# A change to a kernel

A Trainium2 kernel in raw Bass. Each change is traced through the code before it is run; then its result is given, and at the end why.

## The inputs

From the reference program:

~~~python
kernel_name = 'mk_recurrent_d1_jaxref_r4_88aa77'
~~~

The reference program's inputs, by name, type and shape:

~~~text
L0_attn_x_bld: float32 [4, 1024, 256]
L0_attn_Wq: float32 [256, 16, 64]
L0_attn_Wkv_down: float32 [256, 64]
L0_attn_Wk_up: float32 [64, 16, 64]
L0_attn_Wv_up: float32 [64, 16, 64]
L0_attn_Wout: float32 [16, 64, 256]
L0_ffn_wqkv: float32 [2, 256, 1536]
L0_ffn_q_scale: float32 [2, 64]
L0_ffn_k_scale: float32 [2, 64]
L0_ffn_wo: float32 [2, 512, 256]
L0_ffn_ln_g: float32 [2, 256]
L0_ffn_ln_b: float32 [2, 256]
L0_ffn_w1: float32 [2, 256, 1364]
L0_ffn_b1: float32 [2, 1364]
L0_ffn_w2: float32 [2, 682, 256]
L0_ffn_b2: float32 [2, 256]
~~~

## The kernel

This version passes the check below. Parts that the changes do not touch are left out, as marked.

~~~python
from contextlib import ExitStack
import itertools
import numpy as np
import concourse.bass as bass
from concourse import mybir
F32 = mybir.dt.float32
F32R = mybir.dt.float32r
ALU = mybir.AluOpType
ACT = mybir.ActivationFunctionType
AX_X = mybir.AxisListType.X
AX_XY = mybir.AxisListType.XY
P = 128
B, N, D = 4, 1024, 256
KD = D // P
NT = N // P
CH = 512
NC = N // CH
SB = 4
QN = SB * NC
# ... lines 20 to 22 left out
Z = B * NZ
TC = CH // P
DH = 64
LH = 8
LP = LH // 2
INNER = LH * DH
# ... lines 29 to 36 stand in the diff
NEG = -1e30
BIG = 3e38
SLOTS = 5
SQ = 32
def rows_of(j):
    return HW if j < HT - 1 else HREM
def rotary_tables():
    f = np.float32
    half = np.arange(0, DH, 2, dtype=f)
    inv = (f(1.0) / np.power(f(10000.0), half / f(DH))).astype(f)
# ... lines 47 to 54 left out
def semaphores(nc, ctx, prefix, names):
    return {n: ctx.enter_context(nc.semaphore(prefix + n)) for n in names.split()}
def clear(nc, sems):
    with nc.Block() as block:
        @block.gpsimd
        def _(pool):
            for sem in sems.values():
                pool.sem_clear(sem)
def forget(pool, sems):
    for sem in sems.values():
        pool.sem_clear(sem)
def three(pe, out, pairs, start=True, stop=True):
    last, n = None, len(pairs)
    for i, (wh, wl, xh, xl) in enumerate(pairs):
        pe.matmul(out, wh, xh, start=start and i == 0, stop=False)
        pe.matmul(out, wh, xl, start=False, stop=False)
        last = pe.matmul(out, wl, xh, start=False, stop=stop and i == n - 1)
    return last
# ... lines 73 to 84 left out
def stage_front(nc, x, A, G, xnorm, turns, kept, ident, eps, small, wqkv, ps):
    (wqkv_d, q_scale, k_scale, wo, ln_g, ln_b, w1, b1, w2, b2, rot) = A
# ... lines 87 to 89 left out
    b1c, mask = small["b1"], small["mask"]
    H2, HD_, HALF = DH // 2, GH * DH, 3 * INNER // 2
    with ExitStack() as ctx:
# ... lines 93 to 97 left out
        over, last = ({n: sem for n, sem in s.items() if (n in late) == some} for some in (False, True))
# ... lines 99 to 107 left out
        st = sb("f_st", [P, 2 * KD, HALF])
# ... lines 109 to 118 left out
        with nc.Block() as block:
            @block.sync
            def _(sp):
                def tokens(b):
                    sp.dma_start(xtok[:, b, :, :], x[b].rearrange("(t p) d -> p t d", p=P)).then_inc(s[f"x_in{b}"], 16)
                def projection(k):
                    for i in range(2):
                        sp.dma_start(st[:, 2 * k + i, :], wqkv_d[0, k * P:(k + 1) * P, i * HALF:(i + 1) * HALF]
                                     ).then_inc(s[f"w_in{2 * k + i}"], 16)
                tokens(0)
                for l in range(DEPTH):
                    for i, src in enumerate((q_scale, k_scale)):
                        sp.dma_start(qsc[:, l, i, :], src[l].partition_broadcast(P)).then_inc(s["rot_in"], 16)
                sp.dma_start(raw[:, :, :, :], rot).then_inc(s["rot_in"], 16)
                for dst, src in ((wq_s[:, :, :], Wq.rearrange("(k p) h d -> p k (h d)", p=P)),
# ... lines 134 to 136 left out
                    sp.dma_start(dst, src).then_inc(s["g_in"], 16)
# ... lines 138 to 143 left out
                sp.dma_start(turns[0].rearrange("t p f -> p t f"), tab[:, 0, :, :, :].rearrange("p t s d -> p t (s d)")
                             ).then_inc(s["turns0"], 16)
                with nc.allow_non_contiguous_dma(reason="bias columns"):
                    for l in range(DEPTH):
# ... lines 148 to 154 stand in the diff
                        sp.dma_start(dst[:, :, :], src.rearrange("l (k p) -> p l k", p=P)).then_inc(s["load"], 16)
                for b in range(B):
                    sp.wait_ge(s["copied"], NB * (b + 1))
                    sp.dma_start(xnorm[b], xT[:, b, :, :]).then_inc(s[f"xn_out{b}"], 16)
# ... lines 159 to 171 left out
            def _(dve):
# ... lines 173 to 179 left out
                def norms(b):
# ... lines 181 to 183 left out
                    for t in range(NT):
                        dve.tensor_scalar(xtok[:, b, t, :], xtok[:, b, t, :], mv[:, b, t, 0:1], rstd[:, b, t:t + 1],
                                          ALU.subtract, ALU.mult).then_inc(s["xn"], 1)
                def weights(k):
                    for n in (2 * k, 2 * k + 1):
                        cols = slice(n % 2 * HALF, (n % 2 + 1) * HALF)
                        dve.wait_ge(s[f"w_in{n}"], 16)
                        dve.tensor_copy(Wq_hi[:, k, cols], st[:, n, :]).then_inc(s["whi"], 1)
                        dve.wait_ge(s["whi"], n + 1)
                        dve.tensor_tensor(Wq_lo[:, k, cols], st[:, n, :], Wq_hi[:, k, cols], ALU.subtract
                                          ).then_inc(s["wlo"], 1)
# ... lines 195 to 206 left out
                dve.wait_ge(s["wlo"], 4)
            @block.gpsimd
            def _(pool):
# ... lines 210 to 226 left out
                pool.wait_ge(s["copied"], NB * B)
                forget(pool, over)
            @block.tensor
            def _(pe):
                def tokens(b):
                    for kt in range(KD):
                        for c in range(NC):
                            if b:
                                pe.wait_ge(s["copied"], NB * (b - 1) + kt * NC + c + 1)
# ... lines 236 to 281 left out
            def _(act):
                def deviations(b):
                    act.wait_ge(s["moments"], NT * (b + 1))
                    act.activation(dev[:, b, :], mv[:, b, :, 1], ACT.Sqrt, bias=eps[:, :]).then_inc(s["dev"], 1)
# ... lines 286 to 299 left out
                def queries():
                    for k in range(KD):
                        for a in range(2):
                            i = 2 * k + a
                            act.wait_ge(s["g"], i + 1)
                            act.activation(gq_s[:, k, :].rearrange("p (j a n) -> p j a n", j=GP, a=2)[:, :, a, :],
                                           ps[:, 4 + i, :].rearrange("p (j n) -> p j n", j=GP), ACT.Copy,
                                           scale=DH ** -0.5).then_inc(s["g_out"], 1)
# ... lines 308 to 325 left out
class Flow:
    PIECES, FIRST = 12, 4
    TILES = ("load", "split", "proj", "norm", "val", "turn", "scores", "share", "scale", "blocks", "move", "weigh", "divide")
    DUE = {
# ... lines 330 to 333 left out
        "pe": {
            "proj": -3.66, "val": -3.55, "turn": -2.22, "scores": (-1.88, -1.86), "weigh": 0.45, "wo": 4.61,
            "mean": 5.08, "var": 5.31, "centre": 5.44, "up": (5.8, 5.92, 6.16, 6.59, 6.6, 7.04),
            "down": (6.61, 7.05, 7.37, 7.82, 7.87, 8.09)},
        "act": {
            "split": -3.96, "proj": -3.23, "norm": -2.43, "val": -2.47, "turn": -1.76, "divide": 1.05, "mean": 5.63,
            "var": 5.68, "centre": 5.89, "up": (6.24, 6.53, 6.74, 6.99, 7.05, 7.38),
            "gate": (6.43, 6.63, 7.04, 7.18, 7.73, 8.04), "scores": (-1.28, -1.05)},
        "dve": {
# ... lines 343 to 351 stand in the diff
             "weigh": (1, "dve", "divide"), "wo": (2, "dve", "wo"), "mean": (1, "dve", "mean"),
             "var": (1, "act", "var"), "centre": (1, "dve", "centre"), "up": (2, "dve", "up"), "down": (2, "dve", "out")}
    def __init__(self):
        self.T, self.Q = DEPTH * B * NT, DEPTH * B * NC
        self.program = {engine: self.events(engine) for engine in self.DUE}
        self.place()
    def due(self, engine, event):
        kind, n = event[0], event[1]
        at = self.DUE[engine][kind]
        if kind == "bring":
            return at[n - self.FIRST] + (0 if n < self.PIECES else self.T // DEPTH)
# ... lines 363 to 365 left out
    def events(self, engine):
        found = []
        for kind, at in self.DUE[engine].items():
            if kind == "bring":
                some = [(kind, n) for n in range(self.FIRST, DEPTH * self.PIECES)]
            else:
                some = [(kind, n) for n in range(self.T if kind in self.TILES else self.Q)]
                if isinstance(at, tuple):
                    some = [e + (i,) for e in some for i in range(len(at))]
# ... lines 375 to 377 left out
        free, last, keep = [-99.0] * 8, [None] * 8, {}
        self.bank, self.before = {}, {}
# ... lines 380 to 394 left out
def layers(nc, hold, ahead, A, small, wqkv_parts, turns, xnorm, mid, state, ident, ones, eps, ps):
    (wqkv, q_scale, k_scale, wo, ln_g, ln_b, w1, b1, w2, b2, rot) = A
    b1c, b2c, lg, lb, mask = (small[n] for n in ("b1", "b2", "lg", "lb", "mask"))
    flow = Flow()
    T, Q, PIECES, FIRST = flow.T, flow.Q, flow.PIECES, flow.FIRST
    H2, NV, NA, NP, HALF = DH // 2, 5, 3, 2, 3 * INNER // 2
    NB, MOVED = P // SQ, 16 * (P // SQ) ** 2
    with ExitStack() as ctx:
# ... lines 403 to 409 stand in the diff
        xt = sb("l_xt", [P, 2, KD, P])
        tab = sb("l_tab", [P, 2, 2, 2, DH])
        xh, xl = two("l_x", [P, 2, KD, P])
        t1 = sb("l_t1", [P, 2, 2, INNER])
# ... lines 414 to 419 left out
        Kh, Kl = two("l_qk", [P, 5, LP, P])
# ... lines 421 to 424 left out
        PP = sb("l_pp", [P, NP, 4, 2 * P])
        BT = sb("l_bt", [P, NB, 2, 4, 2, SQ])
# ... lines 427 to 435 left out
        rs = sb("l_rs", [P, 2, TC])
        hh, hl = two("l_h", [P, KD, CH])
        ah, al = two("l_act", [P, NA, CH])
        hcen = u
# ... lines 440 to 446 stand in the diff
        slots = lambda g: slice(2, 5, 2) if g % 3 == 2 else slice(2 + g % 3, g % 3 + 4)
        both = lambda g: slice(g % 2, 3 + g % 3, 2 + g % 3 - g % 2)
        own = lambda g: 0 if g % 3 == 0 or leads(g) else 1
# ... lines 450 to 454 left out
        def piece(n):
            l, p, at = n // PIECES, n % PIECES, n % 2
            if p < 4:
                k, c = p // 2, slice(p % 2 * HALF, (p % 2 + 1) * HALF)
                return wqkv[l, k * P:(k + 1) * P, c], st[:, at, :], Wq_hi[:, k, c], Wq_lo[:, k, c]
            if p < 6:
                k = 2 * (p - 4)
                view = st[:, at, 0:2 * D].rearrange("p (k n) -> p k n", k=2)
                return (wo[l, k * P:(k + 2) * P].rearrange("(k p) n -> p k n", p=P), view, Wo_hi[:, k:k + 2, :],
                        Wo_lo[:, k:k + 2, :])
            if p >= 10:
# ... lines 466 to 484 stand in the diff
                "var": lambda q: ("ve", q + 1), "centre": lambda q: ("hn", KD * (q + 1)),
                "up": lambda q, j: ("u", HT * q + j + 1), "down": lambda q, j: ("y", KD * (q + 1))}
        with nc.Block() as block:
            @block.sync
            def _(sp):
                def load(g):
                    l, b, t = place_of(g)
                    src = (xnorm, mid)[l][b]
# ... lines 493 to 495 left out
                    if l:
                        sp.wait_ge(s["out"], 16 * ((g - B * NT) // TC + 1))
                    first = 1 if t == 0 else 0
                    sp.dma_start(xt[:, g % 2, 0, :], src[:, 0, t * P:(t + 1) * P]).then_inc(s[f"x_in{g % 2}"], 16)
                    sp.dma_start(xt[:, g % 2, 1, first:P], src[:, 1, t * P - 1 + first:(t + 1) * P - 1]
                                 ).then_inc(s[f"x_in{g % 2}"], 16)
                    sp.dma_start(tab[:, g % 2, :, :, :].rearrange("p i c d -> p (i c d)"), turns[l, t]
                                 ).then_inc(s[f"tab_in{g % 2}"], 16)
                def bring(n):
                    if n >= FIRST + 2:
# ... lines 506 to 516 stand in the diff
                    l, c = q // (B * NC), q % NC
                    if q:
                        sp.wait_ge(s["out"], 16 * q)
                    src = (xnorm, mid)[l][q % (B * NC) // NC]
                    sp.dma_start(xw[:, :, 1:CH + 1], src[:, :, c * CH:(c + 1) * CH]).then_inc(s["xw_in"], 16)
                def move(g):
                    sp.wait_ge(s["blocks"], 2 * (g + 1))
# ... lines 524 to 534 left out
                def bring_ahead():
                    sp.wait_ge(s["qk"], T)
                    sp.wait_ge(s["vp"], T)
                    for dst, src, landing in ahead:
                        sp.dma_start(dst, src).then_inc(landing, 16)
# ... lines 540 to 554 left out
            def _(pe):
                def proj(g, bank):
                    if g == B * NT:
                        pe.wait_ge(s["wlo"], cut(PIECES + 3))
# ... lines 559 to 564 left out
                def val(g, bank):
                    cols = slice(2 * INNER, 3 * INNER)
                    if g == B * NT:
                        pe.wait_ge(s["wlo"], cut(PIECES + 3))
# ... lines 569 to 578 left out
                def scores(g, h, bank):
                    pe.wait_ge(s["qklo"], g + 1)
                    for jj in range(2):
                        j = 2 * h + jj
                        for i, (q_, k_) in enumerate(((Kh, Kh), (Kh, Kl), (Kl, Kh))):
                            for a in range(2):
                                rows = slice(64 * a, 64 * a + 64)
# ... lines 586 to 607 left out
                def project(q, bank):
                    pe.wait_ge(s["clo"], TC * (q + 1))
                    if q % (B * NC) == 0:
                        pe.wait_ge(s["wlo"], cut(PIECES * (q // (B * NC)) + 5))
# ... lines 612 to 621 left out
                def var(q, bank):
# ... lines 623 to 627 left out
                    last.then_inc(s["var"], 1)
                def centre(q, bank):
                    pe.wait_ge(s["rs"], q + 1)
                    for t in range(TC):
                        last = pe.transpose(ps[:, bank, t * P:(t + 1) * P], rs[:, q % 2, t:t + 1].to_broadcast([P, P]),
# ... lines 633 to 656 stand in the diff
                        sem, value = done[before[0]](*before[1:])
                        pe.wait_ge(s[sem], value)
                    if e[0] == "proj":
                        proj(e[1], flow.bank[e])
# ... lines 661 to 681 left out
            def _(act):
                act.preload_act_table_set("natural_log_exp_and_others")
                def split(g):
# ... lines 685 to 713 left out
                def exps(g, h, bank):
                    i, n = 2 * g + h, width(g)
                    if i >= NP:
                        act.wait_ge(s["blocks"], i - NP + 1)
                    if g >= 2:
                        act.wait_ge(s["rl"], i - 3)
                    for a in range(2):
                        for jj in range(2):
                            at = 2 * a + jj
                            act.wait_ge(s["mx"], 4 * i + 2 * a + 2)
                            act.activation(PP[:, i % NP, at, 0:n], ps[:, bank + a, jj * 2 * P:jj * 2 * P + n], ACT.Exp,
                                           bias=mx[:, g % 2, h, at:at + 1], scale=-1.0, accum_out=sm[:, g % 2, h, at:at + 1]
                                           ).then_inc(s["ex"], 1)
                def divide(g, bank):
# ... lines 728 to 732 left out
                def square(q):
                    act.wait_ge(s["hc"], q + 1)
                    if q:
                        act.wait_ge(s["var"], q)
                    act.activation(lsq[:, :, :], hcen[:, :, :], ACT.Square).then_inc(s["hsq"], 1)
                def deviate(q, bank):
                    act.wait_ge(s["var"], q + 1)
                    if q:
                        act.wait_ge(s["rs"], q)
                    act.activation(ve[:, :], ps[:, bank, 0:TC], ACT.Identity, bias=eps[:, :]).then_inc(s["ve"], 1)
                    act.wait_ge(s["ve"], q + 1)
                    act.activation(vl[:, :], ve[:, :], ACT.Ln).then_inc(s["vl"], 1)
                    act.wait_ge(s["vl"], q + 1)
# ... lines 746 to 752 stand in the diff
                                       ).then_inc(s["hhi"], 1)
                def up(q, j, bank):
# ... lines 755 to 762 stand in the diff
                def gate(q, j):
                    n, mj = HT * q + j, rows_of(j)
                    act.wait_ge(s["u"], n + 1)
                    if n >= NA:
                        act.wait_ge(s["dn"], n - NA + 1)
                    act.activation(ah[0:mj, j % NA, :], u[0:mj, j % 2, :], ACT.Copy).then_inc(s["uhi"], 1)
                for e in flow.program["act"]:
                    if e[0] == "split":
                        split(e[1])
# ... lines 772 to 791 left out
                    elif e[0] == "gate":
                        gate(e[1], e[2])
            @block.vector
            def _(dve):
                def bring(n):
                    l, p = n // PIECES, n % PIECES
# ... lines 798 to 804 stand in the diff
                    for i, (src, hi, lo) in enumerate(split_parts(n)):
                        before = cut(n - 1) + i
                        dve.tensor_copy(hi, src).then_inc(s["whi"], 1)
                        dve.wait_ge(s["whi"], before + 1)
                        dve.tensor_tensor(lo, src, hi, ALU.subtract).then_inc(s["wlo"], 1)
                def rot(g, bank):
# ... lines 811 to 813 left out
                    dve.tensor_reduce(ssq[:, g % 2, :], t1[:, g % 2, :, :].rearrange("p i (h d) -> p (i h) d", d=DH), AX_X,
# ... lines 815 to 848 left out
                def share(g, h):
# ... lines 850 to 854 left out
                def blocks(g, h):
                    i, n = 2 * g + h, width(g)
                    dve.wait_ge(s["scaled"], i + 1)
                    if i == 0:
                        dve.wait_ge(s["blank"], 1)
                    if g:
                        dve.wait_ge(s[f"pt{(g - 1) % 2}"], MOVED * ((g + 1) // 2))
                    dve.transpose(BT[:, :, h, :, 0:n // P, :].rearrange("p j a r q -> p a r j q"),
                                  PP[:, i % NP, :, 0:n].rearrange("p a (r j q) -> p a r j q", j=NB, q=SQ)
                                  ).then_inc(s["blocks"], 1)
                def divide(g, bank):
                    dve.wait_ge(s["chi"], g + 1)
                    cols = slice(g % TC * P, (g % TC + 1) * P)
                    dve.tensor_tensor(cl[:, :, cols], ps[:, bank, :].rearrange("p (j q) -> p j q", j=LP), ch[:, :, cols],
                                      ALU.subtract).then_inc(s["clo"], 1)
                def residual(q, bank):
                    dve.wait_ge(s["xw_in"], 16 * (q + 1))
                    for k in range(KD):
                        dve.wait_ge(s["wo"], KD * q + k + 1)
                        dve.tensor_tensor(xw[:, k, 1:CH + 1], ps[:, bank + k, :], xw[:, k, 1:CH + 1], ALU.add
                                          ).then_inc(s["xw"], 1)
# ... lines 876 to 882 stand in the diff
                    if q + 1 < Q:
                        if (q + 1) % NC:
                            dve.tensor_copy(xw[:, 1, 0:1], xw[:, 1, CH:CH + 1]).then_inc(s["xcol"], 1)
                        else:
                            dve.memset(xw[:, 1, 0:1], 0.0).then_inc(s["xcol"], 1)
                def centre(q, bank):
                    dve.wait_ge(s["rsb"], q + 1)
                    for k in range(KD):
                        dve.scalar_tensor_tensor(out=hcen[:, k, :], in0=hcen[:, k, :], scalar=lg[:, q // (B * NC), k:k + 1],
                                                 in1=ps[:, bank, :], op0=ALU.mult, op1=ALU.mult).then_inc(s["hn"], 1)
                def low(q):
                    for k in range(KD):
                        dve.wait_ge(s["hhi"], KD * q + k + 1)
                        dve.scalar_tensor_tensor(out=hl[:, k, :], in0=hcen[:, k, :], scalar=lb[:, q // (B * NC), k:k + 1],
# ... lines 897 to 907 stand in the diff
                    for k in range(KD):
                        dve.scalar_tensor_tensor(out=xw[:, k, 1:CH + 1], in0=ps[:, bank + k, :],
# ... lines 910 to 915 stand in the diff
                    elif e[0] == "proj":
                        rot(e[1], flow.bank[e])
                    elif e[0] == "turn":
                        turn(e[1], flow.bank[e])
                    elif e[0] == "scores":
                        largest(e[1], e[2], flow.bank[e])
                    elif e[0] == "share":
                        share(e[1], e[2])
                    elif e[0] == "blocks":
                        blocks(e[1], e[2])
                    elif e[0] == "divide":
                        divide(e[1], flow.bank["weigh", e[1]])
                    elif e[0] == "wo":
                        residual(e[1], flow.bank[e])
                    elif e[0] == "mean":
                        mean(e[1], flow.bank[e])
                    elif e[0] == "centre":
# ... lines 933 to 938 stand in the diff
                        output(e[1], flow.bank["down", e[1], 0])
            @block.gpsimd
            def _(pool):
                def split(g):
                    pool.wait_ge(s["xhi"], g + 1)
                    pool.tensor_tensor(xl[:, g % 2, :, :], xt[:, g % 2, :, :], xh[:, g % 2, :, :], ALU.subtract
# ... lines 945 to 948 left out
                def norms(g):
# ... lines 950 to 962 left out
                    view = t1[:, at, :, :].rearrange("p i (h d) -> p (i h) d", d=DH)
                    pool.tensor_tensor(view, view, rn[:, at, :].unsqueeze(2).to_broadcast([P, 2 * LH, DH]), ALU.mult
                                       ).then_inc(s["rnorm"], 1)
                def scale(g, h):
                    i, n = 2 * g + h, width(g)
                    pool.wait_ge(s["rl"], i + 1)
                    view = PP[:, i % NP, :, 0:n]
                    pool.tensor_tensor(view, view, rl[:, g % 2, h, :].unsqueeze(2).to_broadcast([P, 4, n]), ALU.mult
                                       ).then_inc(s["scaled"], 1)
                def deviate(q):
                    pool.wait_ge(s["vr"], q + 1)
                    pool.tensor_tensor(vn[:, :], vr[:, :], vr[:, :], ALU.mult).then_inc(s["vn"], 1)
                    pool.wait_ge(s["vn"], q + 1)
                    pool.tensor_tensor(vn[:, :], vn[:, :], ve[:, :], ALU.mult).then_inc(s["vn2"], 1)
                    pool.wait_ge(s["vn2"], q + 1)
                    pool.tensor_scalar(vn[:, :], vn[:, :], -0.5, 1.5, ALU.mult, ALU.add).then_inc(s["vn3"], 1)
# ... lines 979 to 988 stand in the diff
                    if e[0] == "split":
                        split(e[1])
                    elif e[0] == "norm":
# ... lines 992 to 994 left out
                    elif e[0] == "var":
                        deviate(e[1])
                    elif e[0] == "gate":
                        gate(e[1], e[2])
    return s
def stage_g(nc, s, over, first_in, room, x, kept, xnorm, state, out, ident, ps):
    with ExitStack() as ctx:
        sb = lambda n, sh, dt=F32: ctx.enter_context(nc.sbuf_tensor(n, sh, dt))
        two = lambda n, sh: (sb(n + "_hi", sh, F32R), sb(n + "_lo", sh, F32R))
# ... lines 1004 to 1007 left out
class Plan:
# ... lines 1009 to 1023 left out
    def __init__(self):
# ... lines 1025 to 1050 left out
        some = [(k, a) for k, a in heads if a == 0 or self.long(k)]
# ... lines 1052 to 1085 left out
        at = self.RANK[engine][kind]
# ... lines 1087 to 1097 left out
    def cost(self, engine, event):
# ... lines 1099 to 1109 left out
        if kind == "weigh":
            t = self.units[n][1]
            some = 1 if t == 0 else (t + 2) // 2 if event[2] == 0 else t + 1 - (t + 2) // 2
# ... lines 1113 to 1123 left out
    def needs(self, engine, event):
        kind, n = event[:2]
        out = []
        if kind in ("scores", "share", "exp", "scale", "largest", "blocks"):
# ... lines 1128 to 1132 left out
            tail = lambda kind, k: (kind, k, 1 if self.long(k) else 0)
# ... lines 1134 to 1209 left out
        self.bank, self.before = {}, {}
        done, waiting, clock, at = {}, {}, {engine: 0.0 for engine in self.queues}, {}
        for engine, queues in self.queues.items():
# ... lines 1213 to 1268 left out
    def room(self, event, free, now):
        late = lambda some: max(now, *(free[i] for i in some)) if all(free[i] is not None for i in some) else None
        if event[0] != "scores":
            some = [i for i in range(8) if free[i] is not None]
# ... lines 1273 to 1289 left out
        when = lambda i: max(0.0, free[i] - now) if free[i] is not None else self.HELD
# ... lines 1291 to 1298 left out
        self.before[event] = list(dict.fromkeys(holder[i] for i in banks if holder[i]))
        self.bank[event] = banks if kind == "scores" else banks[0]
        for i, bank in enumerate(banks):
# ... lines 1302 to 1309 left out
def attend_g(nc, s, over, first_in, x, xnorm, state, out, ident, ps, weights, consts):
    Gh, Gl, Oh, Ol, Kh, Kl = weights
    eye, cut = consts
# ... lines 1313 to 1315 left out
    CZ, NCU = TZ * P, 2
    with ExitStack() as ctx:
        sb = lambda n, sh, dt=F32: ctx.enter_context(nc.sbuf_tensor(n, sh, dt))
        two = lambda n, sh: (sb(n + "_hi", sh, F32R), sb(n + "_lo", sh, F32R))
# ... lines 1320 to 1329 left out
        BT = sb("g_bt", [P, 2, 4, WIDE // 4])
# ... lines 1331 to 1336 left out
        past, last = ({n: sem for n, sem in s.items() if (n in late) == some} for some in (False, True))
        flat = ps[:, :, :].rearrange("p c n -> p (c n)")
        heads = plan.heads
        PP = (even[:, :], odd[:, :, :, :].rearrange("p n a c -> p (n a c)"))
# ... lines 1341 to 1364 left out
        def both(k, a):
            low, high = sorted(plan.halves(k, a))
# ... lines 1367 to 1376 left out
        with nc.Block() as block:
            @block.sync
            def _(sp):
                def load_xn(c):
                    sp.wait_ge(s["vt"], 2 * c)
                    sp.dma_start(xn[:, :, :], xnorm[c // NC, :, :, c % NC * CH:(c % NC + 1) * CH]).then_inc(s["xn_in"], 16)
                def load_gate(c):
                    if c:
                        sp.wait_ge(s["back"], 2 * c)
                    sp.dma_start(fT[:, :, :], state[c // NC, :, :, c % NC * CH:(c % NC + 1) * CH]).then_inc(s["f_in"], 16)
                def rows(z):
# ... lines 1388 to 1393 left out
                def move(u):
                    sp.wait_ge(s["blocks"], heads[first[u + 1]])
# ... lines 1396 to 1419 left out
            def _(pe):
# ... lines 1421 to 1441 left out
                def scores(k, banks):
# ... lines 1443 to 1446 left out
                    if k == 0:
                        pe.wait_ge(s["cut"], 4)
                    pe.wait_ge(s["qlo"], at + 1)
                    pe.wait_ge(s["latlo"], z + 1)
                    for jj in range(plan.wide(t) // 2):
                        j = jj if plan.wide(t) == 4 else p % 2
                        for m, own in enumerate(zip(parts(k, 2 * jj), parts(k, 2 * jj + 1))):
                            if len(banks) == 3 and m == 2:
                                pe.wait_ge(s["middle"], plan.thirds[k])
                            for i, (q_, l_) in enumerate(((qh, lath), (qh, latl), (ql, lath))):
                                for a, (c, e) in enumerate(own):
                                    rows = slice(64 * a, 64 * a + 64)
# ... lines 1459 to 1463 left out
                        for i in range(2):
                            for a in range(2):
                                rows = slice(64 * a, 64 * a + 64)
# ... lines 1467 to 1469 left out
                def half(k, i):
# ... lines 1471 to 1479 left out
                    for m, (q_, l_) in enumerate(((qh, lath), (qh, latl), (ql, lath))):
                        for a in range(2):
                            rows, c = slice(64 * a, 64 * a + 64), n // 2 if upper[a] else 0
# ... lines 1483 to 1485 left out
                    for m in range(2):
                        for a in range(2):
                            if upper[a]:
                                rows = slice(64 * a, 64 * a + 64)
# ... lines 1490 to 1493 left out
                def weigh(u, i, bank):
                    b, t, r = units[u]
                    some = range(t + 1) if t == 0 else range((t + 2) // 2) if i == 0 else range((t + 2) // 2, t + 1)
# ... lines 1497 to 1522 left out
                for e in plan.program["pe"]:
                    for before in plan.before[e]:
                        sem, value = done[before[0]](*before[1:])
                        pe.wait_ge(s[sem], value)
# ... lines 1527 to 1543 left out
            def _(act):
# ... lines 1545 to 1551 left out
                def gate(c):
# ... lines 1553 to 1584 left out
                def exps(k, a):
# ... lines 1586 to 1590 left out
                    if u >= 2 and p == 0 and a == 0:
                        act.wait_ge(s["blocks"], heads[first[u - 1]])
                        act.wait_ge(s["rl"], first[u - 1])
                    at = mine(k, a)
                    to = probs(k, a).rearrange("p (i c) -> p i c", i=2) if plan.apart(k) else probs(k, a)
                    act.activation(to, both(k, a) if plan.apart(k) else scored(k, a)[0], ACT.Exp, bias=mx[:, u % 2, at:at + 1],
                                   accum_out=sm[:, u % 2, at:at + 1]).then_inc(s["ex"], 1)
                def move(u):
                    act.wait_ge(s["blocks"], heads[first[u + 1]])
# ... lines 1600 to 1606 left out
                def evacuate(u, bank):
# ... lines 1608 to 1610 left out
                    if u == 0:
                        act.wait_ge(s["cut"], 4)
# ... lines 1613 to 1634 left out
            def _(dve):
                dve.wait_ge(s["kd_in"], 16)
                for i in range(2):
                    dve.tensor_copy(Kh[:, :, i * DH:(i + 1) * DH], kd[:, :, :]).then_inc(s["khi"], 1)
                dve.wait_ge(s["khi"], 2)
                for i in range(2):
                    dve.tensor_tensor(Kl[:, :, i * DH:(i + 1) * DH], kd[:, :, :], Kh[:, :, i * DH:(i + 1) * DH],
                                      ALU.subtract).then_inc(s["klo"], 1)
# ... lines 1643 to 1650 left out
                for a in range(2):
                    for i in range(2):
                        own = slice(64 * a, 64 * a + 64)
                        dve.tensor_copy(cut[own, i, :], tri[own, 1 + i - a, :]).then_inc(s["cut"], 1)
# ... lines 1655 to 1671 left out
                def largest(k, a):
# ... lines 1673 to 1684 left out
                    else:
                        n, at = plan.wide(units[u][1]), plan.bank["scores", k][0]
                        some = ps[:, at:at + 2, 0:n // 2 * keys(u)].rearrange("p a (j n) -> p a j n", n=keys(u))
                        to = mx[:, u % 2, mine(k):mine(k) + n].rearrange("p (j a) -> p a j", a=2)
                        dve.tensor_reduce(to, some, AX_X, ALU.max, negate=True).then_inc(s["mx"], n)
                def share(k):
# ... lines 1691 to 1696 left out
                def blocks(k, a):
# ... lines 1698 to 1703 left out
                    R = units[u][1] + 1
                    to = BT[:, u % 2, :, 0:run(u)].rearrange("p j (h r q) -> p h r j q", r=R, q=32)
                    dve.transpose(to[:, mine(k, a):mine(k, a) + n],
                                  probs(k, a, n).rearrange("p (h r j q) -> p h r j q", r=R, j=4, q=32)).then_inc(s["blocks"], n)
                def gate(z, bank):
# ... lines 1709 to 1735 left out
            def _(pool):
# ... lines 1737 to 1745 left out
                def scale(k):
# ... lines 1747 to 1749 left out
                    view = probs(k, 0, n).rearrange("p (a n) -> p a n", a=n)
                    pool.tensor_tensor(view, view, rl[:, u % 2, mine(k):mine(k) + n].unsqueeze(2).to_broadcast([P, n, keys(u)]),
                                       ALU.mult).then_inc(s["scaled"], 1)
                def divide(u):
# ... lines 1754 to 1756 left out
                    view = ctxu[:, u % NCU, 0:n * P].rearrange("p (j q) -> p j q", j=n)
# ... lines 1758 to 1786 left out
        ps = ctx.enter_context(nc.psum_tensor("ps", [P, 8, CH], F32))
# ... lines 1788 to 1831 left out
~~~

## The check

Each version is built for the chip and then run in the instruction-level simulator with its race detector on. The run must end, and the outputs must be finite and agree with the reference within bounds. A version can fail by a data race, a semaphore race, a deadlock, NaN or inf, wrong values, a read of memory that it has not written, or a refusal by the build. The simulator fills memory that was never written with NaN and refuses most reads of bytes that still belong to an earlier tile.

## Change 1, to the kernel above

~~~diff
--- before.py
+++ after.py
@@ -29,8 +29,10 @@
 DEPTH = 2
 HID = 682
 HT = -(-HID // P)
-HW = -(-HID // HT)
+HW = P
 HREM = HID - (HT - 1) * HW
+HMAIN = (HT - 1) * HW
+UPPER = slice(DH, DH + HREM)
 GH = 16
 GP = GH // 2
 EPS = 1e-5
@@ -148,7 +150,7 @@
                         for i in range(2):
                             sp.dma_start(b1c[0:HW, l, i, 0:HT - 1], b1[l, i * HID:i * HID + (HT - 1) * HW].rearrange(
                                 "(k p) -> p k", p=HW)).then_inc(s["load"], 16)
-                            sp.dma_start(b1c[0:HREM, l, i, HT - 1:HT], b1[l, i * HID + (HT - 1) * HW:(i + 1) * HID
+                            sp.dma_start(b1c[UPPER if i else slice(0, HREM), l, i, HT - 1:HT], b1[l, i * HID + (HT - 1) * HW:(i + 1) * HID
                                                                           ].rearrange("(k p) -> p k", p=HREM)
                                          ).then_inc(s["load"], 16)
                     for dst, src in ((small["b2"], b2), (small["lg"], ln_g), (small["lb"], ln_b)):
@@ -343,9 +345,9 @@
             "bring": (-45.53, -20.84, -5.06, -2.53, -1.95, -1.58, 2.75, 6.91, -3.84, -3.8, -3.51, -3.49, 2.47,
              2.76, 3.67, 3.72, 5.21, 5.57, 6.42, 6.8), "scores": (-1.3, -1.26), "proj": -3.03, "turn": -1.62,
             "wo": 5.26, "mean": 5.44, "centre": 5.92, "up": (6.38, 6.54, 6.85, 7.06, 7.26, 7.66), "out": 8.55,
-            "share": (-1.14, -0.81), "blocks": (-0.51, -0.45), "divide": 1.32, "low": 5.98},
+            "share": (-1.14, -0.81), "blocks": (-0.51, -0.45), "divide": 1.32, "low": 5.98, "tail": 8.2},
         "pool": {
-            "split": -12.69, "norm": -11.35, "var": -3, "gate": (-2.44, -1.97, -1.53, -1.48, -1.23, -0.63),
+            "split": -12.69, "norm": -11.35, "var": -3, "gate": (-2.44, -1.97, -1.53, -1.48, -1.23),
             "scale": (-9.75, -9.39)},
     }
     BANKS = {"proj": (2, "dve", "proj"), "val": (1, "act", "val"), "turn": (2, "dve", "turn"), "scores": (2, "act", "scores"),
@@ -403,7 +405,7 @@
         sb = lambda n, sh, dt=F32: ctx.enter_context(nc.sbuf_tensor(n, sh, dt))
         two = lambda n, sh: (sb(n + "_hi", sh, F32R), sb(n + "_lo", sh, F32R))
         Wq_hi, Wq_lo = wqkv_parts
-        W1_hi, W1_lo = two("l_w1", [P, KD, 2 * HID])
+        W1_hi, W1_lo = two("l_w1", [P, KD, 2 * HMAIN + DH + HREM])
         W2_hi, W2_lo = two("l_w2", [P, HT, D])
         Wo_hi, Wo_lo = two("l_wo", [P, LP, D])
         st = sb("l_st", [P, 2, HALF])
@@ -440,7 +442,7 @@
         s = semaphores(nc, hold, "l_", "x_in0 x_in1 tab_in0 tab_in1 w_in0 w_in1 xw_in xz xhi xlo qk sq ssq clamp lnq rn0 nq nq2 nq3 rn "
                        "rot radd rnorm vp v turn qkhi qklo sc mx ex rl scaled blank blocks pt0 pt1 pv "
                        "chi clo wo xw xcol mean hc hsq var ve vl vr vn vn2 vn3 rs rsb hn hhi hlo upg upa ge u uhi ulo "
-                       "dn y out whi wlo")
+                       "dn y out whi wlo pad tail")
         def place_of(g):
             return g // (B * NT), g % (B * NT) // NT, g % NT
         leads = lambda g: g % NT == 0
@@ -466,19 +468,20 @@
                 k = 3 * (p - 10)
                 view = st[:, at, 0:3 * D].rearrange("p (k n) -> p k n", k=3)
                 return w2[l, k * HW:min((k + 3) * HW, HID)], view, W2_hi[:, k:k + 3, :], W2_lo[:, k:k + 3, :]
-            i, k = (p - 6) // 2, p % 2
-            c = slice(i * HID, (i + 1) * HID)
-            return w1[l, k * P:(k + 1) * P, c], st[:, at, 0:HID], W1_hi[:, k, c], W1_lo[:, k, c]
+            k, c = p % 2, slice((p - 6) // 2 * HID, ((p - 6) // 2 + 1) * HID)
+            return w1[l, k * P:(k + 1) * P, c], st[:, at, 0:HID], W1_hi[:, k, :], W1_lo[:, k, :]
         def split_parts(n):
             _, view, hi, lo = piece(n)
-            if n % PIECES == 10:
-                return [(view[0:HW], hi[0:HW], lo[0:HW])]
             if n % PIECES == 11:
-                return [(view[0:HW, 0:2], hi[0:HW, 0:2], lo[0:HW, 0:2]),
-                        (view[0:HREM, 2], hi[0:HREM, 2], lo[0:HREM, 2])]
+                return [(view[:, 0:2], hi[:, 0:2], lo[:, 0:2])] + [
+                    (view[rows, 2], hi[rows, 2], lo[rows, 2]) for rows in (slice(0, HREM), UPPER)]
+            if 6 <= n % PIECES < 10:
+                i = (n % PIECES - 6) // 2
+                main, tail = slice(i * HMAIN, (i + 1) * HMAIN), slice(2 * HMAIN + i * DH, 2 * HMAIN + i * DH + HREM)
+                return [(view[:, 0:HMAIN], hi[:, main], lo[:, main]), (view[:, HMAIN:HID], hi[:, tail], lo[:, tail])]
             return [(view, hi, lo)]
-        landed = lambda n: 16 * sum(2 if m % PIECES == 11 else 1 for m in range(FIRST + n % 2, n + 1, 2))
-        cut = lambda n: sum(2 if m % PIECES == 11 else 1 for m in range(FIRST, n + 1))
+        landed = lambda n: 16 * sum(3 if m % PIECES == 11 else 1 for m in range(FIRST + n % 2, n + 1, 2))
+        cut = lambda n: sum(3 if m % PIECES == 11 else 2 if 6 <= m % PIECES < 10 else 1 for m in range(FIRST, n + 1))
         done = {"scores": lambda g, h: ("ex", 4 * (2 * g + h + 1)), "proj": lambda g: ("rot", 3 * (g + 1)),
                 "val": lambda g: ("v", g + 1), "turn": lambda g: ("qklo", g + 1),
                 "weigh": lambda g: ("clo", g + 1), "wo": lambda q: ("xw", KD * (q + 1)), "mean": lambda q: ("hc", q + 1),
@@ -506,11 +509,12 @@
                         sp.wait_ge(s["wlo"], cut(n - 2))
                     src, view, _, _ = piece(n)
                     if n % PIECES == 10:
-                        sp.dma_start(view[0:HW], src.rearrange("(k p) n -> p k n", p=HW)).then_inc(s[f"w_in{n % 2}"], 16)
+                        sp.dma_start(view, src.rearrange("(k p) n -> p k n", p=HW)).then_inc(s[f"w_in{n % 2}"], 16)
                     elif n % PIECES == 11:
-                        sp.dma_start(view[0:HW, 0:2], src[0:2 * HW].rearrange("(k p) n -> p k n", p=HW)
+                        sp.dma_start(view[:, 0:2], src[0:2 * HW].rearrange("(k p) n -> p k n", p=HW)
                                      ).then_inc(s[f"w_in{n % 2}"], 16)
-                        sp.dma_start(view[0:HREM, 2], src[2 * HW:2 * HW + HREM]).then_inc(s[f"w_in{n % 2}"], 16)
+                        for rows in (slice(0, HREM), UPPER):
+                            sp.dma_start(view[rows, 2], src[2 * HW:2 * HW + HREM]).then_inc(s[f"w_in{n % 2}"], 16)
                     else:
                         sp.dma_start(view, src).then_inc(s[f"w_in{n % 2}"], 16)
                 def xload(q):
@@ -633,24 +637,36 @@
                                             ident[:, :])
                     last.then_inc(s["rsb"], 1)
                 def up(q, j, bank):
-                    mj = rows_of(j)
                     if j == 0:
                         pe.wait_ge(s["hlo"], KD * (q + 1))
                         if q % (B * NC) == 0:
                             pe.wait_ge(s["wlo"], cut(PIECES * (q // (B * NC)) + 9))
+                    if j == HT - 1:
+                        f = slice(2 * HMAIN, 2 * HMAIN + DH + HREM)
+                        three(pe, ps[0:DH + HREM, bank, :], [(W1_hi[:, k, f], W1_lo[:, k, f], hh[:, k, :], hl[:, k, :])
+                                                             for k in range(KD)]).then_inc(s["upg"], 1)
+                        return
                     for at, i, sem in ((0, 1, "upg"), (1, 0, "upa")):
-                        f = slice(i * HID + j * HW, i * HID + j * HW + mj)
-                        three(pe, ps[0:mj, bank + at, :], [(W1_hi[:, k, f], W1_lo[:, k, f], hh[:, k, :], hl[:, k, :])
-                                                           for k in range(KD)]).then_inc(s[sem], 1)
+                        f = slice(i * HMAIN + j * HW, i * HMAIN + (j + 1) * HW)
+                        three(pe, ps[:, bank + at, :], [(W1_hi[:, k, f], W1_lo[:, k, f], hh[:, k, :], hl[:, k, :])
+                                                        for k in range(KD)]).then_inc(s[sem], 1)
                 def down(q, j, bank):
                     n, mj = HT * q + j, rows_of(j)
-                    pe.wait_ge(s["ulo"], n + 1)
+                    if j == HT - 1:
+                        pe.wait_ge(s["tail"], q + 1)
+                    else:
+                        pe.wait_ge(s["ulo"], (HT - 1) * q + j + 1)
                     if j == 0 and q % (B * NC) == 0:
                         pe.wait_ge(s["wlo"], cut(PIECES * (q // (B * NC)) + 11))
                     for m in range(KD):
                         f = slice(m * P, (m + 1) * P)
-                        last = three(pe, ps[:, bank + m, :], [(W2_hi[0:mj, j, f], W2_lo[0:mj, j, f], ah[0:mj, j % NA, :],
-                                                               al[0:mj, j % NA, :])], start=(j == 0), stop=(j == HT - 1))
+                        if j == HT - 1:
+                            pe.matmul(ps[:, bank + m, :], W2_hi[0:DH + HREM, j, f], ah[0:DH + HREM, j % NA, :], start=False,
+                                      stop=False)
+                            last = pe.matmul(ps[:, bank + m, :], W2_lo[0:mj, j, f], ah[0:mj, j % NA, :], start=False, stop=True)
+                        else:
+                            last = three(pe, ps[:, bank + m, :], [(W2_hi[:, j, f], W2_lo[:, j, f], ah[:, j % NA, :],
+                                                                   al[:, j % NA, :])], start=(j == 0), stop=False)
                     last.then_inc(s["dn"], 1)
                 for e in flow.program["pe"]:
                     for before in flow.before[e]:
@@ -746,7 +762,7 @@
                     act.activation(vr[:, :], vl[:, :], ACT.Exp, scale=-0.5).then_inc(s["vr"], 1)
                 def centre(q):
                     if q:
-                        act.wait_ge(s["upa"], HT * q)
+                        act.wait_ge(s["upg"], HT * q)
                     for k in range(KD):
                         act.wait_ge(s["hn"], KD * q + k + 1)
                         act.activation(hh[:, k, :], hcen[:, k, :], ACT.Identity, bias=lb[:, q // (B * NC), k:k + 1]
@@ -755,8 +771,9 @@
                     n, mj = HT * q + j, rows_of(j)
                     act.wait_ge(s["upg"], n + 1)
                     if j >= 2:
-                        act.wait_ge(s["ulo"], n - 1)
-                    act.activation(u[0:mj, j % 2, :], ps[0:mj, bank, :], ACT.Gelu, bias=b1c[0:mj, q // (B * NC), 1, j:j + 1]
+                        act.wait_ge(s["ulo"], (HT - 1) * q + j - 1)
+                    rows = UPPER if j == HT - 1 else slice(0, mj)
+                    act.activation(u[0:mj, j % 2, :], ps[rows, bank, :], ACT.Gelu, bias=b1c[rows, q // (B * NC), 1, j:j + 1]
                                    ).then_inc(s["ge"], 1)
                     if j in (2, 5):
                         act.preload_act_table_set("natural_log_exp_and_others")
@@ -798,7 +815,7 @@
                     dve.wait_ge(s[f"w_in{n % 2}"], landed(n))
                     if l:
                         sem, value = (("vp", B * NT) if p < 4 else ("wo", KD * B * NC) if p < 6 else
-                                      ("upa", HT * B * NC) if p < 10 else ("dn", HT * B * NC))
+                                      ("upg", HT * B * NC) if p < 10 else ("dn", HT * B * NC))
                         dve.wait_ge(s[sem], value)
                         if p < 4:
                             dve.wait_ge(s["qk"], B * NT)
@@ -876,7 +893,8 @@
                 def mean(q, bank):
                     dve.wait_ge(s["mean"], q + 1)
                     if q:
-                        dve.wait_ge(s["ulo"], HT * q)
+                        dve.wait_ge(s["ulo"], (HT - 1) * q)
+                        dve.wait_ge(s["tail"], q)
                     dve.tensor_tensor(hcen[:, :, :], shifted, ps[:, bank:bank + 1, :].to_broadcast([P, KD, CH]), ALU.subtract
                                       ).then_inc(s["hc"], 1)
                     dve.wait_ge(s["hc"], q + 1)
@@ -897,11 +915,17 @@
                                                  in1=hh[:, k, :], op0=ALU.add, op1=ALU.subtract).then_inc(s["hlo"], 1)
                 def up(q, j, bank):
                     n, mj = HT * q + j, rows_of(j)
-                    dve.wait_ge(s["upa"], n + 1)
+                    if j < HT - 1:
+                        dve.wait_ge(s["upa"], (HT - 1) * q + j + 1)
                     dve.wait_ge(s["ge"], n + 1)
-                    dve.scalar_tensor_tensor(out=u[0:mj, j % 2, :], in0=ps[0:mj, bank + 1, :],
+                    dve.scalar_tensor_tensor(out=u[0:mj, j % 2, :], in0=ps[0:mj, bank + (1 if j < HT - 1 else 0), :],
                                              scalar=b1c[0:mj, q // (B * NC), 0, j:j + 1], in1=u[0:mj, j % 2, :],
                                              op0=ALU.add, op1=ALU.mult).then_inc(s["u"], 1)
+                def tail(q):
+                    j = HT - 1
+                    dve.wait_ge(s["uhi"], HT * (q + 1))
+                    dve.tensor_tensor(ah[UPPER, j % NA, :], u[0:HREM, j % 2, :], ah[0:HREM, j % NA, :], ALU.subtract
+                                      ).then_inc(s["tail"], 1)
                 def output(q, bank):
                     dve.wait_ge(s["dn"], HT * (q + 1))
                     dve.wait_ge(s["xcol"], min(q + 2, Q))
@@ -910,6 +934,10 @@
                                                  scalar=b2c[:, q // (B * NC), k:k + 1], in1=xw[:, k, 1:CH + 1],
                                                  op0=ALU.add, op1=ALU.add).then_inc(s["y"], 1)
                 dve.memset(xw[:, 1, 0:1], 0.0).then_inc(s["xcol"], 1)
+                blank = slice(2 * HMAIN + HREM, 2 * HMAIN + DH)
+                for some in (W1_hi[:, :, blank], W1_lo[:, :, blank], W2_hi[32:DH, HT - 1, :]):
+                    dve.memset(some.bitcast(F32), 0.0).then_inc(s["pad"], 1)
+                dve.wait_ge(s["pad"], 3)
                 for e in flow.program["dve"]:
                     if e[0] == "bring":
                         bring(e[1])
@@ -933,6 +961,8 @@
                         centre(e[1], flow.bank[e])
                     elif e[0] == "low":
                         low(e[1])
+                    elif e[0] == "tail":
+                        tail(e[1])
                     elif e[0] == "up":
                         up(e[1], e[2], flow.bank[e])
                     elif e[0] == "out":
@@ -979,10 +1009,8 @@
                     pool.wait_ge(s["vn3"], q + 1)
                     pool.tensor_tensor(rs[:, q % 2, :], vn[:, :], vr[:, :], ALU.mult).then_inc(s["rs"], 1)
                 def gate(q, j):
-                    mj = rows_of(j)
                     pool.wait_ge(s["uhi"], HT * q + j + 1)
-                    pool.tensor_tensor(al[0:mj, j % NA, :], u[0:mj, j % 2, :], ah[0:mj, j % NA, :], ALU.subtract
-                                       ).then_inc(s["ulo"], 1)
+                    pool.tensor_tensor(al[:, j % NA, :], u[:, j % 2, :], ah[:, j % NA, :], ALU.subtract).then_inc(s["ulo"], 1)
                 pool.memset(xt[:, 0, 1, 0:1], 0.0).then_inc(s["xz"], 1)
                 pool.memset(BT[:, :, :, :, :, :], 0.0).then_inc(s["blank"], 1)
                 for e in flow.program["pool"]:
~~~

### Trace

1. Hunks in order.
- Constants: HW becomes 128. With HID=682 and P=128, HT=6, HREM=42, HMAIN=640 and UPPER=64:106.
- The b1 tail load for i=1 lands at partitions 64:106.
- DVE gains a `tail` event at 8.2, and pool gate drops from six entries to five.
- W1 width changes from 1364 to 1386. Semaphores `pad` and `tail` are new.
- `piece`, `split_parts`, `landed`, `cut` and the w2 DMAs change.
- PE `up` and `down` change for j=5. The `centre` wait moves from upa to upg.
- ACT `up` waits and rows, the bring wait, the `mean` waits and DVE `up` change. `tail`, three memsets and the dispatch are added. Pool `gate` uses full rows.

2. Weight shapes. Pieces 6..9 load 682 columns into st. Part one covers columns 0:640 into i*640. Part two covers 640:682 into 1280:1322 (i=0) or 1344:1386 (i=1). The end, 1386, is the allocated width. Growth is 22*KD*4*2 = 352 bytes per partition, which is small. Piece 10 takes w2 rows 0:384. Piece 11 starts at 384: two full tiles, then `src[256:298]`, exactly 42 rows, sent to partitions 0:42 and 64:106.

3. Are the counts right? Piece 11 issues three DMAs and `landed` counts 3 at odd parity. `split_parts` gives 2 parts for p 6..9, 1 for p=10 and 3 for p=11, as `cut` says. cut(5)=2, cut(9)=10, cut(10)=11, cut(11)=14. `before = cut(n - 1) + i` for n=6 gives 2 and 3, matching the increments. The shared w_in semaphore has no early fill: bring(n) on SP waits for wlo cut(n-2), which comes after DVE waited for landed(n-2).

4. Is any byte read by the tail matmul unwritten? PE `up` j=5 reads W1 columns 1280:1386. Columns 1322:1344 come from `blank` in both hi and lo, and the others from the splits. W2_hi[0:106, 5] is read: 0:42 and 64:106 come from the splits, and 42:64 from the memset of 32:64. Rows 32:42 are zeroed first and then overwritten on the same engine, with `dve.wait_ge(s["pad"], 3)` between. Layer 1 rewrites only 0:42 and 64:106, so the zeros stay.

5. The moving rows ah[42:64, 2] were not written by gate j=5. Could they be NaN? Slot 2 was written over all 128 rows by gate j=2 of the same q. They are finite and meet zero weights. Rows 64:106 come from `tail`. The sums are hi*hi from rows 0:42, hi*lo from rows 64:106, and lo*hi from the second matmul: the three former products.

6. Operand legality. ACT reads ps[64:106] with bias b1c[64:106] and writes u[0:42]. DVE `tail` has both SBUF inputs at partition 0 and its output at 64, so the two-input quadrant hazard in the Trainium skill's VectorE page does not arise. The UPPER split reads st and W2_hi both at 64. The 32:64 memset spans one quadrant. The matmul has M=106 and N=512, one bank. `some.bitcast(F32)` keeps the element size; zero is exact in F32R. Whether the builder objects to an F32 writer of F32R matmul data the Trainium skill does not say, and no printed line shows a refusal.

7. PSUM tail. Only `bank` is written at j=5, with start on the first matmul. DVE reads ps[0:42, bank + 0] after ge n+1, and ge follows the ACT read, so the readers never meet. `done["up"]` still uses u, incremented six times per q. The second bank is idle but reserved.

8. Semaphore counts. upg rises 6 per q. upa rises 5, and DVE waits 5q+j+1 only for j<5. ulo rises 5 per q. `down` waits 5q+j+1. ACT `up` j=2 waits 5q+1 (gate 0), and j=5 waits 5q+4 (gate 3, the last pool reader of u slot 1). These agree.

9. Does upg HT*q protect hh as upa did? For j<5 upg precedes the upa matmuls, but the j=5 increment comes after every matmul of q. The Trainium skill's TensorE page states matmuls complete in program order. The same holds for overwriting W1 at upg 48. hl is written by `low` after hhi, behind that same ACT wait.

10. u is also hcen. Slot 1's j=5 readers are ACT gate and DVE `tail`; tail waits uhi 6(q+1). `mean` of q+1 waits ulo 5(q+1) and tail q+1, so both slots are free. For al slot 2, j=5 no longer writes it. Gate j=2 of the next q has uhi behind `dn >= n-2`, beyond the last read at j=2.

11. ah[64:106, 2] is written by `tail`. Its previous reader is down j=2. ACT gate j=5 waited dn 6q+3, and tail follows via uhi. The next writer, gate j=2 of q+1, waits dn 6q+6, which includes down j=5. PE `down` j=5 waits tail q+1, covering uhi transitively.

12. Could the new DVE event deadlock? The offset per q is left out, but residual(q+1) at 5.26 needs out(q) at 8.55 earlier on DVE, so the period exceeds 3.29; four tiles fit. Then tail(q) at 8.2 precedes mean(q+1) at 9.44 and out(q) at 8.55. Tail needs ACT gate 5 (8.04), which needs down j=2 (PE 7.37), before the blocked down j=5 (8.09). PE scores at 8.12 and 8.14 queue behind down 5, but their DVE consumer is at 8.70, after tail. ACT exps at 7.95 need largest at 7.74 and blocks at 7.55, both before 8.2. No cycle appears.

13. Layer boundary. bring 18 at 35.67 waits upg 48, produced near 35.04. bring 22 at 38.42 waits dn 48, whose tail is at 36.2. Last-trip order holds. Pool gate has five events with e[2] 0..4, and none writes the tail.

14. b1c: the main load takes 640 elements as 5 columns of 128; the tails are 42 each. The DMA count on load is unchanged. Rows 42:64 of the last column are never read.

15. Weighing. The riskiest new access is PE reading ah[0:106, 2]: stale rows 42:64, closed by the 32:64 zero memset and the full gate j=2, and rows 64:106, closed by `pe.wait_ge(s["tail"], q + 1)`. Remaining doubt lies in the F32 memset of F32R storage and left-out users of the changed counts. The forecast is a pass.

Verdict before the run: it passes the check (chance of passing: 82 in 100).

### Result

The version passed the check. It also gave the right result on a Trainium2 chip.

## Why change 1 passed

A near version failed with a data race:

~~~text
RaceCondition: Serialization hazard (Pool instruction with Q7 core 4 writing SBUF partitions 64-79 then Pool instruction with Q7 core 0 writing SBUF partitions 64-79): the earlier instruction is Pool instruction #140 and engine Pool is only synchronized with Pool instructions through #136 when the current instruction issues; two Q7 cores both reading, or both writing, the same 16 SBUF partitions at the same time can corrupt data and hang the Pool engine (seen on trn2 hardware). Make the Pool engine wait for the earlier instruction's completion before it issues the current one.
Earlier instruction:
[cut]
~~~

From that version to this one (the hunks that bear on the fault; 5 others are left out):

~~~diff
--- before.py
+++ after.py
@@ -346,7 +346,7 @@
              2.76, 3.67, 3.72, 5.21, 5.57, 6.42, 6.8), "scores": (-1.3, -1.26), "proj": -3.03, "turn": -1.62,
             "wo": 5.26, "mean": 5.44, "centre": 5.92, "up": (6.38, 6.54, 6.85, 7.06, 7.26, 7.66), "out": 8.55,
-            "share": (-1.14, -0.81), "blocks": (-0.51, -0.45), "divide": 1.32, "low": 5.98},
+            "share": (-1.14, -0.81), "blocks": (-0.51, -0.45), "divide": 1.32, "low": 5.98, "tail": 8.2},
         "pool": {
-            "split": -12.69, "norm": -11.35, "var": -3, "gate": (-2.44, -1.97, -1.53, -1.48, -1.23, -0.63),
+            "split": -12.69, "norm": -11.35, "var": -3, "gate": (-2.44, -1.97, -1.53, -1.48, -1.23),
             "scale": (-9.75, -9.39)},
     }
@@ -918,4 +922,9 @@
                                              scalar=b1c[0:mj, q // (B * NC), 0, j:j + 1], in1=u[0:mj, j % 2, :],
                                              op0=ALU.add, op1=ALU.mult).then_inc(s["u"], 1)
+                def tail(q):
+                    j = HT - 1
+                    dve.wait_ge(s["uhi"], HT * (q + 1))
+                    dve.tensor_tensor(ah[UPPER, j % NA, :], u[0:HREM, j % 2, :], ah[0:HREM, j % NA, :], ALU.subtract
+                                      ).then_inc(s["tail"], 1)
                 def output(q, bank):
                     dve.wait_ge(s["dn"], HT * (q + 1))
@@ -999,8 +1010,6 @@
                     pool.tensor_tensor(rs[:, q % 2, :], vn[:, :], vr[:, :], ALU.mult).then_inc(s["rs"], 1)
                 def gate(q, j):
-                    mj = rows_of(j)
                     pool.wait_ge(s["uhi"], HT * q + j + 1)
-                    to = ah[UPPER, j % NA, :] if j == HT - 1 else al[:, j % NA, :]
-                    pool.tensor_tensor(to, u[0:mj, j % 2, :], ah[0:mj, j % NA, :], ALU.subtract).then_inc(s["ulo"], 1)
+                    pool.tensor_tensor(al[:, j % NA, :], u[:, j % 2, :], ah[:, j % NA, :], ALU.subtract).then_inc(s["ulo"], 1)
                 pool.memset(xt[:, 0, 1, 0:1], 0.0).then_inc(s["xz"], 1)
                 pool.memset(BT[:, :, :, :, :, :], 0.0).then_inc(s["blank"], 1)
~~~

The easiest place to break was the tail product: the low half of u[0:42] must land in `ah[UPPER, ...]`, partitions 64 to 105. The near version let Pool write it: `to = ah[UPPER, j % NA, :] if j == HT - 1 else al[:, j % NA, :]`. The rule comes from the message: no two Q7 cores may both read, or both write, the same 16 partitions at once. Cores are counted from the operand's start partition, so with an output starting at 64, core 0 writes 64-79. A start-0 instruction over 128 partitions has core 4 writing 64-79. The message reports exactly this: #140's core 4, then core 0, with Pool synchronized only through #136. The cut message does not name the later instruction; the tail `gate` is the likely one, and #140 likely any full-height Pool write, not necessarily the same tile. The wait on `uhi` orders ACT before Pool, and evidently did not cover #140.

Here `tail` does the subtraction with `dve.tensor_tensor(ah[UPPER, j % NA, :], ...)`, placed by `"tail": 8.2`, and Pool's `gate` tuple has five entries. Pool's remaining `gate` writes `al[:, j % NA, :]` from start 0, so core k keeps the same partitions. The operand values are otherwise covered: rows 42:64 of `ah` are finite from j=2 and meet zero weights.

The trace in hindsight. The forecast was right. Steps 4, 5 and 11 carried it: padded weights, finite stale rows and the lifetime of `ah` slot 2. The recounted values hold, among them 352 bytes, `cut(11)` = 14 and `upg` 48. The gap is the Pool rule: step 13 notes that no `gate` event writes the tail, but not why that matters, and no step checks the Pool operands' start partitions. Step 12 assumed a period of four tiles, since the offset per q is left out. The pass settles the doubt about `some.bitcast(F32)` on F32R storage and, for this build, the order of events; the chip result adds that the output is right on trn2.

To carry over. When a change moves a Pool operand to a nonzero start partition, count the Q7 cores from that start and check neighbouring Pool instructions for a different core on the same 16 partitions without a completion wait between them.
